# A change to a kernel

A Trainium2 kernel in Tile for eight cores. Each change is traced through the code before it is run; then its result is given, and at the end why.

## The kernel

This version passes the check below. Lines that stand in the diff are not repeated here, as marked.

~~~python
# ... lines 1 to 7 stand in the diff
ALU = mybir.AluOpType
ACT = mybir.ActivationFunctionType
AX = mybir.AxisListType
EPS = 1e-5
DT = 0.125
GROUPS = [list(range(8))]
def input_shard_spec():
    return {"x": (("core_a", "core_b", "hbm"), None, None)}
def kernel(tc, ins, outs):
# ... lines 17 to 27 stand in the diff
        A = st([128, 4, 512], BF, "A")
        X = st([128, 2, 512], BF, "X")
        w1n = st([128, 2, 128], BF, "w1n")
        w2n = st([128, 256], BF, "w2n")
        fcw = st([128, 128], BF, "fcw")
        adj = ins["adj"].rearrange("(p k) m -> p k m", k=4)
        nc.sync.dma_start(A[:, 0:2, :], adj[:, 0:2, :])
        nc.scalar.dma_start(A[:, 2:4, :], adj[:, 2:4, :])
# ... lines 36 to 369 stand in the diff
~~~

## The check

Each version is built for the chip and then run in the instruction-level simulator with its race detector on. The run must end, and the outputs must be finite and agree with the reference within bounds. A version can fail by a data race, a semaphore race, a deadlock, NaN or inf, wrong values, a read of memory that it has not written, or a refusal by the build. The simulator fills memory that was never written with NaN and refuses most reads of bytes that still belong to an earlier tile. Tile gives a tile its slot at its first write; tiles of one tag take their slots in the order in which the code first writes them, while other ready work may be reordered; a deadlock over slots is found when the kernel is built.

## Change 1, to the kernel above

~~~diff
--- before.py
+++ after.py
@@ -1,7 +1,6 @@
 import concourse.bass as bass
 import concourse.tile as tile
 from concourse import mybir
-from concourse.kernels.custom_comms.mesh import tile_mesh_allgather_device
 from math import comb
 BF = mybir.dt.bfloat16
 F32 = mybir.dt.float32
@@ -17,11 +16,14 @@
     nc = tc.nc
     out = outs[0]
     V, S, P, T = nc.vector, nc.scalar, nc.gpsimd, nc.tensor
-    with tc.sbuf_pool(name="c", bufs=1) as sb, tc.psum_pool(name="ps", bufs=4) as ps:
+    with tc.sbuf_pool(name="c", bufs=1) as sb, tc.psum_pool(name="pm", bufs=6) as pm, tc.psum_pool(name="pf", bufs=2) as pf:
         def st(shape, dt, name):
             return sb.tile(shape, dt, name=name)
-        def big(dt=F32):
-            return ps.tile([128, 1024 if dt == F32 else 2048], dt, name="big", tag="big")
+        def bank(dt=F32):
+            return pm.tile([128, 512 if dt == F32 else 1024], dt, name="bank", tag="bank")
+        def fbank(dt=F32):
+            return pf.tile([128, 512 if dt == F32 else 1024], dt, name="fbank", tag="fbank")
+        S.preload_act_table_set("natural_log_exp_and_others")
         wn = st([128, 128], BF, "wn")
         vec = st([8, 128], BF, "vec")
         al = st([128, 4], BF, "al")
@@ -36,334 +38,379 @@
         nc.sync.dma_start(X[:], ins["x"].rearrange("b (p k) d -> p b (k d)", k=4))
         nc.scalar.dma_start(wn[:], ins["L1_gnn_w"][:, :])
         nc.sync.dma_start(w1n[:], ins["L0_gnn_W1"].rearrange("(c p) d -> p c d", c=2))
-        nc.gpsimd.dma_start(al[:], ins["L1_gnn_alpha_train"].rearrange("(p k) -> p k", k=4))
-        nc.gpsimd.dma_start(vec[4:5, :], ins["L1_gnn_d"][:].unsqueeze(0))
-        nc.gpsimd.dma_start(vec[5:6, :], ins["L1_gnn_fc_in_b"][:].unsqueeze(0))
-        nc.gpsimd.dma_start(vec[0:2, :], ins["L0_gnn_g1"].rearrange("(c p) -> c p", c=2))
-        nc.gpsimd.dma_start(vec[2:4, :], ins["L0_gnn_be1"].rearrange("(c p) -> c p", c=2))
-        nc.gpsimd.dma_start(vec[6:7, :], ins["L0_gnn_g2"][:].unsqueeze(0))
-        nc.gpsimd.dma_start(vec[7:8, :], ins["L0_gnn_be2"][:].unsqueeze(0))
+        nc.sync.dma_start(vec[4:5, :], ins["L1_gnn_d"][:].unsqueeze(0))
         nc.scalar.dma_start(fcw[:], ins["L1_gnn_fc_in_w"][:, :])
-        nc.sync.dma_start(w2n[:], ins["L0_gnn_W2"][:, :])
+        nc.sync.dma_start(vec[5:6, :], ins["L1_gnn_fc_in_b"][:].unsqueeze(0))
+        nc.sync.dma_start(vec[0:2, :], ins["L0_gnn_g1"].rearrange("(c p) -> c p", c=2))
+        nc.sync.dma_start(vec[2:4, :], ins["L0_gnn_be1"].rearrange("(c p) -> c p", c=2))
+        nc.sync.dma_start(vec[6:7, :], ins["L0_gnn_g2"][:].unsqueeze(0))
+        nc.sync.dma_start(vec[7:8, :], ins["L0_gnn_be2"][:].unsqueeze(0))
         ident = st([128, 128], BF, "ident")
-        P.memset(ident[:], 1.0)
-        P.affine_select(out=ident[:], in_=ident[:], compare_op=ALU.is_equal, fill=0.0, base=0,
-                        pattern=[[-1, 128]], channel_multiplier=1)
         ones = st([128, 128], BF, "ones")
         V.memset(ones[:], 1.0)
+        P.affine_select(out=ident[:], in_=ones[:], compare_op=ALU.is_equal, fill=0.0, base=0,
+                        pattern=[[-1, 128]], channel_multiplier=1)
+        nc.gpsimd.dma_start(al[:], ins["L1_gnn_alpha_train"].rearrange("(p k) -> p k", k=4))
+        nc.gpsimd.dma_start(w2n[:], ins["L0_gnn_W2"][:, :])
         mones = st([128, 1], BF, "mones")
         V.memset(mones[:], -1.0)
         eps = st([128, 1], F32, "eps")
         V.memset(eps[:], EPS)
+        one1 = st([128, 1], F32, "one1")
+        V.memset(one1[:], 1.0)
         Cb = st([128, 128], BF, "Cb")
         V.tensor_scalar(Cb[:], ident[:], 1.0 / 128, None, ALU.subtract)
         coefs = sorted({comb(k, j) for k in range(8) for j in range(k + 1)})
         sid = {}
         for c in coefs + [9]:
             sid[c] = st([128, 128], BF, f"sid{c}")
-            P.tensor_scalar(sid[c][:], ident[:], DT * c, None, ALU.mult)
-        tp = big(BF)
-        T.transpose(tp[:, 0:128], wn[:], ident[:])
-        T.transpose(tp[:, 128:136], vec[:], ident[0:8, 0:8])
-        T.transpose(tp[:, 256:384], w1n[:, 0, :], ident[:])
-        T.transpose(tp[:, 384:512], w1n[:, 1, :], ident[:])
-        T.transpose(tp[:, 512:640], w2n[:, 0:128], ident[:])
-        T.transpose(tp[:, 640:768], w2n[:, 128:256], ident[:])
-        wT = st([128, 128], BF, "wT")
-        V.tensor_copy(wT[:], tp[:, 0:128])
-        vc = st([128, 8], F32, "vc")
-        V.tensor_copy(vc[:], tp[:, 128:136])
-        w1T = st([128, 256], BF, "w1T")
-        V.tensor_copy(w1T[:], tp[:, 256:512])
-        w2T = st([128, 256], BF, "w2T")
-        V.tensor_copy(w2T[:], tp[:, 512:768])
-        dc = st([128, 1], F32, "dc")
-        V.tensor_scalar(dc[:], vc[:, 4:5], 0.0, 1.0, ALU.max, ALU.min)
-        wTd = st([128, 128], BF, "wTd")
-        V.tensor_scalar(wTd[:], wT[:], dc[:], None, ALU.mult)
-        A4 = A[:].rearrange("p k (q j) -> p k j q", j=4)
-        Ad = st([128, 4, 128], BF, "Ad")
-        for k in range(4):
-            P.affine_select(out=Ad[:, k, :], in_=A4[:, k, k, :], compare_op=ALU.is_equal, fill=0.0, base=0,
-                            pattern=[[-1, 128]], channel_multiplier=1)
-        rs = st([128, 4], F32, "rs")
-        V.tensor_reduce(rs[:], A[:], AX.X, ALU.add)
-        dps = big()
-        for j in range(4):
-            for k in range(4):
-                T.matmul(dps[:, j:j + 1], lhsT=A4[:, k, j, :], rhs=ones[:, 0:1], start=(k == 0), stop=False)
-            T.matmul(dps[:, j:j + 1], lhsT=Ad[:, j, :], rhs=mones[:], start=False, stop=True)
-        AT = st([128, 4, 512], BF, "AT")
-        for h in range(2):
-            at = big(BF)
-            for jj in range(2):
-                j = h * 2 + jj
-                for k in range(4):
-                    o = (jj * 4 + k) * 128
-                    o = jj * 1024 + k * 128
-                    T.transpose(at[:, o:o + 128], A4[:, k, j, :], ident[:])
-                if jj == 0:
-                    V.tensor_copy(AT[:, j, :], at[:, 0:512])
-                else:
-                    S.copy(AT[:, j, :], at[:, 1024:1536])
-        deg = st([128, 4], F32, "deg")
-        V.scalar_tensor_tensor(deg[:], dps[:, 0:4], 1.0, rs[:], ALU.add, ALU.add)
-        sq = st([128, 4], F32, "sq")
-        S.activation(sq[:], deg[:], ACT.Sqrt)
-        dinv = st([128, 4], F32, "dinv")
-        V.reciprocal(dinv[:], sq[:])
-        Xs = st([128, 2, 4, 128], BF, "Xs")
-        Xv = X[:].rearrange("p b (k d) -> p b k d", k=4)
-        dR = st([128, 4, 128], BF, "dR")
-        for k in range(4):
-            V.tensor_scalar(Xs[:, :, k, :], Xv[:, :, k, :], dinv[:, k:k + 1], None, ALU.mult)
-            V.tensor_scalar(dR[:, k, :], ident[:], dinv[:, k:k + 1], None, ALU.mult)
-        drp = big()
-        T.matmul(drp[:, 0:512], lhsT=ones[:], rhs=dR[:].rearrange("p k q -> p (k q)"), start=True, stop=True)
-        drow = st([128, 512], F32, "drow")
-        S.copy(drow[:], drp[:, 0:512])
-        agg = big()
-        for b in range(2):
-            for j in range(4):
-                T.matmul(agg[:, b * 512 + j * 128:b * 512 + (j + 1) * 128], lhsT=Xs[:, b, j, :], rhs=ident[:],
-                         start=(j == 0), stop=False, skip_group_check=True)
-            for j in range(4):
-                T.matmul(agg[:, b * 512:(b + 1) * 512], lhsT=Xs[:, b, j, :], rhs=AT[:, j, :], start=False, stop=(j == 3),
-                         skip_group_check=True)
-        aggT = st([128, 2, 512], BF, "aggT")
-        for b in range(2):
-            V.tensor_tensor(aggT[:, b, :], agg[:, b * 512:(b + 1) * 512], drow[:], ALU.mult)
-        h1 = []
+            V.tensor_scalar(sid[c][:], ident[:], DT * c, None, ALU.mult)
         ex1 = st([128, 2, 3], F32, "ex1")
         V.memset(ex1[:], 1.0)
-        for c in range(2):
-            hp = big()
-            h1.append(hp)
-            bs = st([128, 2, 6], F32, f"bs{c}")
-            for b in range(2):
-                T.matmul(hp[:, b * 512:(b + 1) * 512], lhsT=w1T[:, c * 128:(c + 1) * 128], rhs=aggT[:, b, :],
-                         start=True, stop=True)
-                V.bn_stats(bs[:, b, :], hp[:, b * 512:(b + 1) * 512])
-            V.bn_aggr(ex1[:, c, 1:3], bs[:].rearrange("p b s -> p (b s)"))
-        ev1 = st([128, 8, 6], F32, "ev1")
-        tile_mesh_allgather_device(tc, ev1[:], ex1[:].rearrange("p c s -> p (c s)"), "R p f -> S p R f", replica_groups=GROUPS)
-        mv1 = st([128, 2, 2], F32, "mv1")
-        for c in range(2):
-            V.bn_aggr(mv1[:, c, :], ev1[:, :, 3 * c:3 * c + 3])
-        s1 = st([128, 2], F32, "s1")
-        t1 = st([128, 2], F32, "t1")
-        sd1 = st([128, 2], F32, "sd1")
-        S.activation(sd1[:], mv1[:, :, 1], ACT.Sqrt, bias=eps[:])
-        V.reciprocal(s1[:], sd1[:])
-        V.tensor_tensor(s1[:], s1[:], vc[:, 0:2], ALU.mult)
-        V.tensor_tensor(t1[:], mv1[:, :, 0], s1[:], ALU.mult)
-        V.tensor_tensor(t1[:], vc[:, 2:4], t1[:], ALU.subtract)
-        hT = st([128, 2, 2, 512], BF, "hT")
-        for c in range(2):
-            for b in range(2):
-                S.activation(hT[:, c, b, :], h1[c][:, b * 512:(b + 1) * 512], ACT.Relu, bias=t1[:, c:c + 1], scale=s1[:, c:c + 1])
-        o2 = big()
         ex2 = st([128, 3], F32, "ex2")
         V.memset(ex2[:], 1.0)
-        bs2 = st([128, 2, 6], F32, "bs2")
-        for b in range(2):
+        ev1 = st([128, 8, 6], F32, "ev1")
+        ev2 = st([128, 8, 3], F32, "ev2")
+        GX = st([128, 8, 2, 4, 64], BF, "GX")
+        every = [st([128, 8, 512], BF, f"every{b}") for b in range(2)]
+        pid = nc.tensor.partition_id()
+        with tc.collective(replica_groups=GROUPS, shared_outs=[ev1[:], ev2[:], GX[:], every[0][:], every[1][:]], sems=5) as cc:
+            A4 = A[:].rearrange("p k (q j) -> p k j q", j=4)
+            rs = st([128, 4], F32, "rs")
+            junkA = st([128, 512], BF, "junkA")
+            V.tensor_reduce(rs[:, 0:2], A[:, 0:2, :], AX.X, ALU.add)
+            for k in range(2, 4):
+                S.activation(junkA[:], A[:, k, :], ACT.Copy, accum_out=rs[:, k:k + 1])
+            Ad = st([128, 4, 128], BF, "Ad")
+            dps = bank()
+            for k in range(4):
+                P.affine_select(out=Ad[:, k, :], in_=A4[:, k, k, :], compare_op=ALU.is_equal, fill=0.0, base=0,
+                                pattern=[[-1, 128]], channel_multiplier=1)
+            for j in range(4):
+                for k in range(4):
+                    T.matmul(dps[:, j:j + 1], lhsT=A4[:, k, j, :], rhs=ones[:, 0:1], start=(k == 0), stop=False)
+                T.matmul(dps[:, j:j + 1], lhsT=Ad[:, j, :], rhs=mones[:], start=False, stop=True)
+            AT = st([128, 4, 512], BF, "AT")
+            ats = [bank(BF), bank(BF)]
+            for j in range(4):
+                at = ats[j // 2]
+                for k in range(4):
+                    o = (j % 2) * 512 + k * 128
+                    T.transpose(at[:, o:o + 128], A4[:, k, j, :], ident[:])
+            deg = st([128, 4], F32, "deg")
+            V.scalar_tensor_tensor(deg[:], dps[:, 0:4], 1.0, rs[:], ALU.add, ALU.add)
+            dinv = st([128, 4], F32, "dinv")
+            S.activation(deg[:], deg[:], ACT.Ln)
+            S.activation(dinv[:], deg[:], ACT.Exp, scale=-0.5)
+            V.tensor_copy(AT[:, 0:2, :].rearrange("p j n -> p (j n)"), ats[0][:])
+            S.copy(AT[:, 2, :], ats[1][:, 0:512])
+            S.copy(AT[:, 3, :], ats[1][:, 512:1024])
+            Xs = st([128, 2, 4, 128], BF, "Xs")
+            Xv = X[:].rearrange("p b (k d) -> p b k d", k=4)
+            dR = st([128, 4, 128], BF, "dR")
+            for k in range(4):
+                V.tensor_scalar(Xs[:, :, k, :], Xv[:, :, k, :], dinv[:, k:k + 1], None, ALU.mult)
+            for k in range(4):
+                V.tensor_scalar(dR[:, k, :], ident[:], dinv[:, k:k + 1], None, ALU.mult)
+            tp = fbank(BF)
+            T.transpose(tp[:, 0:128], wn[:], ident[:])
+            T.transpose(tp[:, 256:384], w1n[:, 0, :], ident[:])
+            T.transpose(tp[:, 384:512], w1n[:, 1, :], ident[:])
+            wT = st([128, 128], BF, "wT")
+            w1T = st([128, 256], BF, "w1T")
+            V.tensor_copy(w1T[:], tp[:, 256:512])
+            drp = bank()
+            agg = [bank(), bank()]
+            drow = st([128, 512], F32, "drow")
+            aggT = st([128, 2, 512], BF, "aggT")
+            h1 = {}
+            bs = st([128, 2, 2, 6], F32, "bs")
+            def do_agg(b):
+                for j in range(4):
+                    T.matmul(agg[b][:, j * 128:(j + 1) * 128], lhsT=Xs[:, b, j, :], rhs=ident[:],
+                             start=(j == 0), stop=False, skip_group_check=True)
+                for j in range(4):
+                    T.matmul(agg[b][:], lhsT=Xs[:, b, j, :], rhs=AT[:, j, :], start=False, stop=(j == 3),
+                             skip_group_check=True)
+            def do_w1(b):
+                for c in range(2):
+                    h1[c, b] = bank()
+                    T.matmul(h1[c, b][:], lhsT=w1T[:, c * 128:(c + 1) * 128], rhs=aggT[:, b, :], start=True, stop=True)
+            do_agg(0)
+            T.matmul(drp[:], lhsT=ones[:], rhs=dR[:].rearrange("p k q -> p (k q)"), start=True, stop=True)
+            S.copy(drow[:], drp[:])
+            do_agg(1)
+            V.tensor_tensor(aggT[:, 0, :], agg[0][:], drow[:], ALU.mult)
+            do_w1(0)
+            V.tensor_tensor(aggT[:, 1, :], agg[1][:], drow[:], ALU.mult)
+            do_w1(1)
+            for b in range(2):
+                for c in range(2):
+                    V.bn_stats(bs[:, c, b, :], h1[c, b][:])
             for c in range(2):
-                T.matmul(o2[:, b * 512:(b + 1) * 512], lhsT=w2T[:, c * 128:(c + 1) * 128], rhs=hT[:, c, b, :],
-                         start=(c == 0), stop=(c == 1))
-            V.bn_stats(bs2[:, b, :], o2[:, b * 512:(b + 1) * 512])
-        V.bn_aggr(ex2[:, 1:3], bs2[:].rearrange("p b s -> p (b s)"))
-        ev2 = st([128, 8, 3], F32, "ev2")
-        tile_mesh_allgather_device(tc, ev2[:], ex2[:], "R p f -> S p R f", replica_groups=GROUPS)
-        ab = st([128, 4], F32, "ab")
-        S.activation(ab[:], al[:], ACT.Sigmoid)
-        V.tensor_scalar(ab[:], ab[:], DT * 0.5, None, ALU.mult)
-        G = st([128, 4, 512], BF, "G")
-        G4 = G[:].rearrange("p k (q j) -> p k j q", j=4)
-        for k in range(4):
-            V.tensor_tensor(A4[:, k, k, :], A4[:, k, k, :], ident[:], ALU.subtract)
-            V.tensor_scalar(G[:, k, :], A[:, k, :], ab[:, k:k + 1], None, ALU.mult)
-        GT = [st([128, 4, 512], BF, f"GT{i}") for i in range(3)]
-        for h in range(2):
-            gt = big(BF)
-            for jj in range(2):
-                j = h * 2 + jj
-                for k in range(4):
-                    o = jj * 1024 + k * 128
-                    T.transpose(gt[:, o:o + 128], G4[:, k, j, :], ident[:])
-                if jj == 0:
-                    V.tensor_copy(GT[0][:, j, :], gt[:, 0:512])
+                V.bn_aggr(ex1[:, c, 1:3], bs[:, c].rearrange("p b s -> p (b s)"))
+            inc = cc.remote_dma_broadcast_einops(ev1[:].rearrange("p r f -> p r f"), ex1[:].rearrange("p c s -> p (c s)"),
+                                                 remote_sem=cc.sems[0], repeat="R p f -> S p R f")
+            cc.wait_inc(cc.sems[0], inc, acquire=[ev1[:]])
+            mv1 = st([128, 2, 2], F32, "mv1")
+            for c in range(2):
+                V.bn_aggr(mv1[:, c, :], ev1[:, :, 3 * c:3 * c + 3])
+            T.transpose(tp[:, 128:136], vec[:], ident[0:8, 0:8])
+            T.transpose(tp[:, 512:640], w2n[:, 0:128], ident[:])
+            T.transpose(tp[:, 640:768], w2n[:, 128:256], ident[:])
+            vc = st([128, 8], F32, "vc")
+            V.tensor_copy(vc[:], tp[:, 128:136])
+            w2T = st([128, 256], BF, "w2T")
+            S.copy(w2T[:], tp[:, 512:768])
+            V.tensor_copy(wT[:], tp[:, 0:128])
+            s1 = st([128, 2], F32, "s1")
+            t1 = st([128, 2], F32, "t1")
+            S.activation(s1[:], mv1[:, :, 1], ACT.Ln, bias=eps[:])
+            S.activation(s1[:], s1[:], ACT.Exp, scale=-0.5)
+            V.tensor_tensor(s1[:], s1[:], vc[:, 0:2], ALU.mult)
+            V.tensor_tensor(t1[:], mv1[:, :, 0], s1[:], ALU.mult)
+            V.tensor_tensor(t1[:], t1[:], vc[:, 2:4], ALU.subtract)
+            t1p = st([128, 1], F32, "t1p")
+            V.tensor_scalar(t1p[:], t1[:, 0:1], -1.0, None, ALU.mult)
+            hT = st([128, 2, 2, 512], BF, "hT")
+            o2 = {}
+            bs2 = st([128, 2, 6], F32, "bs2")
+            for b in range(2):
+                S.activation(hT[:, 0, b, :], h1[0, b][:], ACT.Relu, bias=t1p[:], scale=s1[:, 0:1])
+                V.tensor_scalar(hT[:, 1, b, :], h1[1, b][:], s1[:, 1:2], t1[:, 1:2], ALU.mult, ALU.max)
+            for b in range(2):
+                o2[b] = bank()
+                for c in range(2):
+                    T.matmul(o2[b][:], lhsT=w2T[:, c * 128:(c + 1) * 128], rhs=hT[:, c, b, :], start=(c == 0), stop=(c == 1))
+                V.bn_stats(bs2[:, b, :], o2[b][:])
+            V.bn_aggr(ex2[:, 1:3], bs2[:].rearrange("p b s -> p (b s)"))
+            ab = st([128, 4], F32, "ab")
+            S.activation(ab[:], al[:], ACT.Exp, scale=-1.0)
+            V.tensor_scalar(ab[:], ab[:], 1.0, 2.0 / DT, ALU.add, ALU.mult)
+            V.reciprocal(ab[:], ab[:])
+            G = st([128, 4, 512], BF, "G")
+            G4 = G[:].rearrange("p k (q j) -> p k j q", j=4)
+            for k in range(4):
+                V.tensor_tensor(A4[:, k, k, :], A4[:, k, k, :], ident[:], ALU.subtract)
+                V.tensor_scalar(G[:, k, :], A[:, k, :], ab[:, k:k + 1], None, ALU.mult)
+            GT = st([128, 4, 512], BF, "GT")
+            for h in range(2):
+                gt = fbank(BF)
+                for jj in range(2):
+                    for k in range(4):
+                        o = jj * 512 + k * 128
+                        T.transpose(gt[:, o:o + 128], G4[:, k, h * 2 + jj, :], ident[:])
+                if h == 0:
+                    V.tensor_copy(GT[:, 0:2, :].rearrange("p j n -> p (j n)"), gt[:])
                 else:
-                    S.copy(GT[0][:, j, :], gt[:, 1024:1536])
-        for i in range(2):
-            for h in range(2):
-                gp = big()
-                for jj in range(2):
-                    j = h * 2 + jj
-                    for k in range(4):
-                        T.matmul(gp[:, jj * 512:(jj + 1) * 512], lhsT=G4[:, k, j, :], rhs=GT[i][:, k, :],
-                                 start=(k == 0), stop=(k == 3))
-                    if jj == 0:
-                        V.tensor_copy(GT[i + 1][:, j, :], gp[:, 0:512])
-                    else:
-                        S.copy(GT[i + 1][:, j, :], gp[:, 512:1024])
-        wp = big()
-        T.matmul(wp[:, 0:128], lhsT=wT[:], rhs=wTd[:], start=True, stop=True)
-        D = st([128, 128], BF, "D")
-        V.scalar_tensor_tensor(D[:], wp[:, 0:128], DT, sid[1][:], ALU.mult, ALU.subtract)
-        Pb = st([128, 9, 128], BF, "Pb")
-        Pf = st([128, 9, 128], F32, "Pf")
-        V.tensor_copy(Pb[:, 0, :], Cb[:])
-        V.tensor_copy(Pf[:, 0, :], Cb[:])
-        for k in range(8):
-            pp = big()
-            T.matmul(pp[:, 0:128], lhsT=D[:], rhs=Pb[:, k, :], start=True, stop=True)
-            V.tensor_tensor(Pf[:, k + 1, :], pp[:, 0:128], Pf[:, k, :], ALU.add)
-            V.tensor_copy(Pb[:, k + 1, :], Pf[:, k + 1, :])
-        fcs = {}
-        fbs = st([128, 9, 3], BF, "fbs")
-        V.memset(fbs[:], 0.0)
-        for j in range(9):
-            c = comb(8, j)
-            if c not in fcs:
-                fcs[c] = st([128, 128], BF, f"fcs{c}")
-                P.tensor_scalar(fcs[c][:], fcw[:], float(c), None, ALU.mult)
-            V.tensor_scalar(fbs[:, j, j % 3:j % 3 + 1], vc[:, 5:6], float(c), None, ALU.mult)
-        M = st([128, 9, 128], BF, "M")
-        vr = st([3, 3, 256], BF, "vr")
-        for i in range(3):
-            mp = big()
-            for jj in range(3):
-                j = 3 * i + jj
-                o = mp[:, jj * 128:(jj + 1) * 128]
-                T.matmul(o, lhsT=fcs[comb(8, j)][:], rhs=Pb[:, 8 - j, :], start=(jj == 0), stop=(j == 8), skip_group_check=True)
-                for q in range(0, 8 - j):
-                    cc = comb(q + j, j)
-                    if j == 0 and q == 0:
-                        cc = 9
-                    T.matmul(o, lhsT=sid[cc][:], rhs=Pb[:, q, :], start=False, stop=(q == 7 - j), skip_group_check=True)
-                T.matmul(mp[0:3, 512:640], lhsT=fbs[:, j, :], rhs=Pb[:, 8 - j, :], start=(jj == 0), stop=(jj == 2))
-            V.tensor_copy(M[:, 3 * i:3 * i + 3, :], mp[:, 0:384].rearrange("p (j e) -> p j e", j=3))
-            for b in range(2):
-                V.tensor_copy(vr[:, i, b * 128:(b + 1) * 128], mp[0:3, 512:640])
-        sel = st([128, 3, 3], BF, "sel")
-        V.memset(sel[:], 0.0)
-        V.memset(sel[:, 0, 0:1], 1.0 / 128)
-        V.memset(sel[:, 1, 1:2], 1.0)
-        V.memset(sel[:, 2, 2:3], 1.0)
-        ones5 = st([128, 512], BF, "ones5")
-        V.memset(ones5[:], 1.0)
-        grp = big()
-        T.matmul(grp[0:3, 0:512], lhsT=sel[:, 0, :], rhs=ones5[:], start=True, stop=False)
-        for i in range(2):
-            for j in range(4):
-                T.matmul(grp[0:3, 0:512], lhsT=sel[:, i + 1, :], rhs=GT[i][:, j, :], start=False, stop=(i == 1 and j == 3))
-        gr = st([3, 512], BF, "gr")
-        V.tensor_copy(gr[:], grp[0:3, 0:512])
-        xT = st([128, 2, 512], BF, "xT")
-        xtp = big(BF)
-        for b in range(2):
-            for k in range(4):
-                T.transpose(xtp[:, b * 1024 + k * 128:b * 1024 + (k + 1) * 128], Xv[:, b, k, :], ident[:])
-            V.tensor_copy(xT[:, b, :], xtp[:, b * 1024:b * 1024 + 512])
-        mv2 = st([128, 2], F32, "mv2")
-        V.bn_aggr(mv2[:], ev2[:])
-        s2 = st([128, 1], F32, "s2")
-        t2 = st([128, 1], F32, "t2")
-        sd2 = st([128, 1], F32, "sd2")
-        S.activation(sd2[:], mv2[:, 1:2], ACT.Sqrt, bias=eps[:])
-        V.reciprocal(s2[:], sd2[:])
-        V.tensor_tensor(s2[:], s2[:], vc[:, 6:7], ALU.mult)
-        V.tensor_tensor(t2[:], mv2[:, 0:1], s2[:], ALU.mult)
-        V.tensor_tensor(t2[:], vc[:, 7:8], t2[:], ALU.subtract)
-        Cs = st([128, 128], BF, "Cs")
-        V.tensor_scalar(Cs[:], Cb[:], s2[:], None, ALU.mult)
-        tb = st([128, 2, 128], BF, "tb")
-        V.tensor_scalar(tb[:, 0, :], ones[:], t2[:], None, ALU.mult)
-        V.tensor_scalar(tb[:, 1, :], tb[:, 0, :], -1.0, t2[:], ALU.mult, ALU.add)
-        wsp = big()
-        for c in range(2):
-            T.matmul(wsp[:, c * 128:(c + 1) * 128], lhsT=w2n[:, c * 128:(c + 1) * 128], rhs=Cs[:], start=(c == 0), stop=True,
-                     skip_group_check=True)
-        w2s = st([128, 256], BF, "w2s")
-        V.tensor_copy(w2s[:], wsp[:, 0:256])
-        z = big()
-        for bank in range(2):
-            first = True
-            for hl in range(2):
-                for g in range(4):
-                    T.matmul(z[:, bank * 512 + g * 128:bank * 512 + (g + 1) * 128], lhsT=tb[:, hl, :], rhs=Cb[:], start=first, stop=False,
-                             skip_group_check=True)
-                    first = False
-            for kk in range(2):
-                k = bank * 2 + kk
-                for b in range(2):
-                    o = z[:, k * 256 + b * 128:k * 256 + (b + 1) * 128]
-                    T.matmul(o, lhsT=xT[:, b, k * 128:(k + 1) * 128], rhs=Cb[:], start=False, stop=False, skip_group_check=True)
-                    for c in range(2):
-                        T.matmul(o, lhsT=hT[:, c, b, k * 128:(k + 1) * 128], rhs=w2s[:, c * 128:(c + 1) * 128], start=False,
-                                 stop=(c == 1), skip_group_check=True)
-        def layernorm(zp, dst, nm):
-            ss = st([128, 8], F32, f"ss{nm}")
-            junk = st([128, 8, 128], F32, f"junk{nm}")
-            for g in range(8):
-                S.activation(junk[:, g, :], zp[:, g * 128:(g + 1) * 128], ACT.Square, accum_out=ss[:, g:g + 1])
-            sdv = st([128, 8], F32, f"sdv{nm}")
-            S.activation(sdv[:], ss[:], ACT.Sqrt, bias=eps[:], scale=1.0 / 128)
-            rst = st([128, 8], F32, f"rst{nm}")
-            V.reciprocal(rst[:], sdv[:])
-            for g in range(8):
-                V.tensor_scalar(dst(g), zp[:, g * 128:(g + 1) * 128], rst[:, g:g + 1], None, ALU.mult)
-        y = st([128, 8, 128], BF, "y")
-        layernorm(z, lambda g: y[:, g, :], "a")
-        U = st([128, 3, 2, 512], BF, "U")
-        ytp = big(BF)
-        for b in range(2):
-            for k in range(4):
-                T.transpose(ytp[:, b * 1024 + k * 128:b * 1024 + (k + 1) * 128], y[:, k * 2 + b, :], ident[:])
-            V.tensor_copy(U[:, 0, b, :], ytp[:, b * 1024:b * 1024 + 512])
-        for i in range(2):
-            up = big()
-            for b in range(2):
-                for j in range(4):
-                    T.matmul(up[:, b * 512:(b + 1) * 512], lhsT=y[:, j * 2 + b, :], rhs=GT[i][:, j, :], start=(j == 0), stop=(j == 3))
-                if b == 0:
-                    V.tensor_copy(U[:, i + 1, b, :], up[:, 0:512])
-                else:
-                    S.copy(U[:, i + 1, b, :], up[:, 512:1024])
-        zprev = None
-        for stage in (2, 1, 0):
-            zp = big()
-            for bank in range(2):
-                first = True
-                for kk in range(2):
-                    k = bank * 2 + kk
-                    T.matmul(zp[:, k * 256:(k + 1) * 256], lhsT=gr[:, k * 128:(k + 1) * 128], rhs=vr[:, stage, :], start=first, stop=False,
-                             skip_group_check=True)
-                    first = False
-                for kk in range(2):
-                    k = bank * 2 + kk
-                    for b in range(2):
-                        for i in range(3):
-                            T.matmul(zp[:, k * 256 + b * 128:k * 256 + (b + 1) * 128], lhsT=U[:, i, b, k * 128:(k + 1) * 128],
-                                     rhs=M[:, 3 * stage + i, :], start=False,
-                                     stop=(zprev is None and i == 2), skip_group_check=True)
-            if zprev is not None:
+                    S.copy(GT[:, 2:4, :].rearrange("p j n -> p (j n)"), gt[:])
+            gs = st([128, 2, 4, 64], BF, "gs")
+            for i in range(2):
+                gp = fbank()
                 for j in range(4):
                     for k in range(4):
-                        T.matmul(zp[:, k * 256:(k + 1) * 256], lhsT=GT[2][:, j, k * 128:(k + 1) * 128], rhs=zprev[:, j, :], start=False,
-                                 stop=(j == 3), skip_group_check=True)
-            if stage:
-                zprev = st([128, 4, 256], BF, f"Z{stage}")
-                for k in range(4):
-                    if k % 2 == 0:
-                        V.tensor_copy(zprev[:, k, :], zp[:, k * 256:(k + 1) * 256])
-                    else:
-                        S.copy(zprev[:, k, :], zp[:, k * 256:(k + 1) * 256])
-        o_sb = st([128, 2, 4, 128], BF, "o_sb")
-        layernorm(zp, lambda g: o_sb[:, g % 2, g // 2, :], "b")
-        every = st([128, 8, 1024], BF, "every")
-        tile_mesh_allgather_device(tc, every[:], o_sb[:].rearrange("p b k d -> p (b k d)"), "R p f -> S p R f", replica_groups=GROUPS)
-        ov = out.rearrange("r (p k) d -> p r (k d)", k=4)
-        ev = every[:].rearrange("p r (b f) -> p (r b) f", b=2)
-        nc.sync.dma_start(ov[:, 0:8, :], ev[:, 0:8, :])
-        nc.scalar.dma_start(ov[:, 8:16, :], ev[:, 8:16, :])
+                        rhs = GT[:, k, bass.ds(pid * 64, 64)] if i == 0 else gs[:, 0, k, :]
+                        T.matmul(gp[:, j * 64:(j + 1) * 64], lhsT=G4[:, k, j, :], rhs=rhs, start=(k == 0), stop=(k == 3))
+                S.copy(gs[:, i, :, :].rearrange("p j c -> p (j c)"), gp[:, 0:256])
+            inc = cc.remote_dma_broadcast_einops(GX[:].rearrange("p r i j c -> p r (i j c)"), gs[:].rearrange("p i j c -> p (i j c)"),
+                                                 remote_sem=cc.sems[1], repeat="R p f -> S p R f")
+            cc.wait_inc(cc.sems[1], inc, acquire=[GX[:]])
+            inc = cc.remote_dma_broadcast_einops(ev2[:], ex2[:], remote_sem=cc.sems[2], repeat="R p f -> S p R f")
+            cc.wait_inc(cc.sems[2], inc, acquire=[ev2[:]])
+            xT = st([128, 2, 512], BF, "xT")
+            xtp = fbank(BF)
+            for b in range(2):
+                for k in range(4):
+                    T.transpose(xtp[:, b * 512 + k * 128:b * 512 + (k + 1) * 128], Xv[:, b, k, :], ident[:])
+            S.copy(xT[:].rearrange("p b n -> p (b n)"), xtp[:])
+            z = [bank(), bank()]
+            for b in range(2):
+                for k in range(4):
+                    T.matmul(z[b][:, k * 128:(k + 1) * 128], lhsT=xT[:, b, k * 128:(k + 1) * 128], rhs=Cb[:], start=(k == 0), stop=False,
+                             skip_group_check=True)
+            dc = st([128, 1], F32, "dc")
+            V.tensor_scalar(dc[:], vc[:, 4:5], 0.0, 1.0, ALU.max, ALU.min)
+            wTd = st([128, 128], BF, "wTd")
+            V.tensor_scalar(wTd[:], wT[:], dc[:], None, ALU.mult)
+            wp = fbank()
+            T.matmul(wp[:, 0:128], lhsT=wT[:], rhs=wTd[:], start=True, stop=True)
+            D = st([128, 128], BF, "D")
+            V.scalar_tensor_tensor(D[:], wp[:, 0:128], DT, sid[1][:], ALU.mult, ALU.subtract)
+            Pb = st([128, 9, 128], BF, "Pb")
+            Pf = st([128, 9, 128], F32, "Pf")
+            V.tensor_copy(Pb[:, 0, :], Cb[:])
+            V.tensor_copy(Pf[:, 0, :], Cb[:])
+            for k in range(8):
+                pp = fbank()
+                T.matmul(pp[:, 0:128], lhsT=D[:], rhs=Pb[:, k, :], start=True, stop=True)
+                V.tensor_tensor(Pf[:, k + 1, :], pp[:, 0:128], Pf[:, k, :], ALU.add)
+                V.tensor_copy(Pb[:, k + 1, :], Pf[:, k + 1, :])
+            fcs = {}
+            fbs = st([128, 9, 9], BF, "fbs")
+            V.memset(fbs[:], 0.0)
+            for j in range(9):
+                c = comb(8, j)
+                if c not in fcs:
+                    fcs[c] = st([128, 128], BF, f"fcs{c}")
+                    V.tensor_scalar(fcs[c][:], fcw[:], float(c), None, ALU.mult)
+                V.tensor_scalar(fbs[:, j, j:j + 1], vc[:, 5:6], float(c), None, ALU.mult)
+            M = st([128, 9, 128], BF, "M")
+            for i in (2, 1, 0):
+                mp = fbank()
+                for jj in range(3):
+                    j = 3 * i + jj
+                    o = mp[:, jj * 128:(jj + 1) * 128]
+                    T.matmul(o, lhsT=fcs[comb(8, j)][:], rhs=Pb[:, 8 - j, :], start=(jj == 0), stop=(j == 8), skip_group_check=True)
+                    for q in range(0, 8 - j):
+                        cq = comb(q + j, j)
+                        if j == 0 and q == 0:
+                            cq = 9
+                        T.matmul(o, lhsT=sid[cq][:], rhs=Pb[:, q, :], start=False, stop=(q == 7 - j), skip_group_check=True)
+                S.copy(M[:, 3 * i:3 * i + 3, :].rearrange("p j e -> p (j e)"), mp[:, 0:384])
+            vp = fbank()
+            for j in range(9):
+                T.matmul(vp[0:9, 0:128], lhsT=fbs[:, j, :], rhs=Pb[:, 8 - j, :], start=(j == 0), stop=(j == 8))
+            vr = st([9, 128], BF, "vr")
+            S.copy(vr[:], vp[0:9, 0:128])
+            def gx(i, j, k):
+                return GX[:, 2 * k:2 * k + 2, i, j, :]
+            gc = st([128, 4, 9], BF, "gc")
+            V.memset(gc[:], 1.0)
+            def matvec(lh, src, dst, n):
+                p = fbank()
+                for k in range(4):
+                    for j in range(4):
+                        T.matmul(p[:, k * n:(k + 1) * n], lhsT=lh(j, k), rhs=gc[:, j, src:src + n], start=(j == 0), stop=(j == 3))
+                S.copy(gc[:, :, dst:dst + n], p[:, 0:4 * n].rearrange("p (k n) -> p k n", k=4))
+            matvec(lambda j, k: GT[:, j, k * 128:(k + 1) * 128], 0, 1, 1)
+            matvec(lambda j, k: GT[:, j, k * 128:(k + 1) * 128], 1, 2, 1)
+            matvec(lambda j, k: gx(1, j, k), 0, 3, 3)
+            matvec(lambda j, k: gx(1, j, k), 3, 6, 3)
+            gr = st([9, 512], BF, "gr")
+            grp = fbank(BF)
+            for k in range(4):
+                T.transpose(grp[0:9, k * 128:(k + 1) * 128], gc[:, k, :], ident[:])
+            S.copy(gr[:], grp[0:9, 0:512])
+            mv2 = st([128, 2], F32, "mv2")
+            with tc.high_priority():
+                V.bn_aggr(mv2[:], ev2[:])
+                s2 = st([128, 1], F32, "s2")
+                t2 = st([128, 1], F32, "t2")
+                S.activation(s2[:], mv2[:, 1:2], ACT.Ln, bias=eps[:])
+                S.activation(s2[:], s2[:], ACT.Exp, scale=-0.5)
+                V.tensor_tensor(s2[:], s2[:], vc[:, 6:7], ALU.mult)
+                Cs = st([128, 128], BF, "Cs")
+                V.tensor_scalar(Cs[:], Cb[:], s2[:], None, ALU.mult)
+                V.tensor_tensor(t2[:], mv2[:, 0:1], s2[:], ALU.mult)
+                V.tensor_tensor(t2[:], vc[:, 7:8], t2[:], ALU.subtract)
+                tb = st([128, 2, 128], BF, "tb")
+                V.tensor_scalar(tb[:, 0, :], ones[:], t2[:], None, ALU.mult)
+                V.tensor_scalar(tb[:, 1, :], tb[:, 0, :], -1.0, t2[:], ALU.mult, ALU.add)
+                wsp = bank()
+                for c in range(2):
+                    T.matmul(wsp[:, c * 128:(c + 1) * 128], lhsT=w2n[:, c * 128:(c + 1) * 128], rhs=Cs[:], start=(c == 0), stop=True,
+                             skip_group_check=True)
+                w2s = st([128, 256], BF, "w2s")
+                S.copy(w2s[:], wsp[:, 0:256])
+                Cb4 = Cb[:].unsqueeze(1).to_broadcast([128, 4, 128])
+                for b in range(2):
+                    for hl in range(2):
+                        T.matmul(z[b][:], lhsT=tb[:, hl, :], rhs=Cb4, start=False, stop=False, skip_group_check=True)
+                    for k in range(4):
+                        for c in range(2):
+                            T.matmul(z[b][:, k * 128:(k + 1) * 128], lhsT=hT[:, c, b, k * 128:(k + 1) * 128], rhs=w2s[:, c * 128:(c + 1) * 128],
+                                     start=False, stop=(c == 1), skip_group_check=True)
+            def layernorm(zp, dst, nm):
+                ss = st([128, 4], F32, f"ss{nm}")
+                mv = st([128, 2, 2], F32, f"mv{nm}")
+                b6 = st([128, 2, 6], F32, f"b6{nm}")
+                junk = st([128, 2, 128], F32, f"junk{nm}")
+                rst = st([128, 4], F32, f"rst{nm}")
+                for g in range(2):
+                    S.activation(junk[:, g, :], zp[:, g * 128:(g + 1) * 128], ACT.Square, accum_out=ss[:, g:g + 1])
+                    V.bn_stats(b6[:, g, :], zp[:, (g + 2) * 128:(g + 3) * 128])
+                for g in range(2):
+                    V.bn_aggr(mv[:, g, :], b6[:, g, :])
+                S.activation(rst[:, 0:2], ss[:, 0:2], ACT.Ln, bias=eps[:], scale=1.0 / 128)
+                S.activation(rst[:, 2:4], mv[:, :, 1], ACT.Ln, bias=eps[:])
+                S.activation(rst[:], rst[:], ACT.Exp, scale=-0.5)
+                for g in range(2):
+                    V.tensor_scalar(dst(g), zp[:, g * 128:(g + 1) * 128], rst[:, g:g + 1], None, ALU.mult)
+                    S.activation(dst(g + 2), zp[:, (g + 2) * 128:(g + 3) * 128], ACT.Copy, scale=rst[:, g + 2:g + 3])
+            y = st([128, 2, 4, 128], BF, "y")
+            U = st([128, 3, 2, 512], BF, "U")
+            for b in range(2):
+                with tc.high_priority():
+                    layernorm(z[b], lambda g: y[:, b, g, :], f"a{b}")
+            Zp = {}
+            for b in range(2):
+                Zp[0, b] = fbank()
+                for k in range(4):
+                    T.matmul(Zp[0, b][:, k * 128:(k + 1) * 128], lhsT=gr[:, k * 128:(k + 1) * 128], rhs=vr[:], start=(k == 0), stop=False,
+                             skip_group_check=True)
+            def do_u(i, b):
+                up = bank()
+                for j in range(4):
+                    rhs = GT[:, j, :] if i == 1 else GX[:, :, 0, j, :]
+                    T.matmul(up[:], lhsT=y[:, b, j, :], rhs=rhs, start=(j == 0), stop=(j == 3))
+                if i == 1:
+                    V.tensor_copy(U[:, i, b, :], up[:])
+                else:
+                    S.copy(U[:, i, b, :], up[:])
+            def do_yT(b):
+                yp = bank(BF)
+                for k in range(4):
+                    T.transpose(yp[:, k * 128:(k + 1) * 128], y[:, b, k, :], ident[:])
+                V.tensor_copy(U[:, 0, b, :], yp[:, 0:512])
+            Zs = {}
+            def do_m(stage, b):
+                if stage:
+                    Zp[stage, b] = bank()
+                zp = Zp[stage, b]
+                for k in range(4):
+                    for i in range(3):
+                        T.matmul(zp[:, k * 128:(k + 1) * 128], lhsT=U[:, i, b, k * 128:(k + 1) * 128], rhs=M[:, 3 * stage + i, :],
+                                 start=(stage > 0 and k == 0 and i == 0), stop=(stage == 2 and i == 2), skip_group_check=True)
+            def do_app(stage, b):
+                zp = Zp[stage, b]
+                for j in range(4):
+                    for k in range(4):
+                        T.matmul(zp[:, k * 128:(k + 1) * 128], lhsT=gx(1, j, k), rhs=Zs[stage + 1, b][:, j, :], start=False, stop=(j == 3),
+                                 skip_group_check=True)
+            def evac(stage, b):
+                zp = Zp[stage, b]
+                zs = Zs[stage, b] = st([128, 4, 128], BF, f"Z{stage}{b}")
+                V.tensor_copy(zs[:, 0:2, :].rearrange("p k e -> p (k e)"), zp[:, 0:256])
+                S.copy(zs[:, 2:4, :].rearrange("p k e -> p (k e)"), zp[:, 256:512])
+            o_sb = [st([128, 4, 128], BF, f"o_sb{b}") for b in range(2)]
+            ov = out.rearrange("(r b) (p k) d -> p r b (k d)", b=2, k=4)
+            def finish(b):
+                with tc.high_priority():
+                    layernorm(Zp[0, b], lambda g: o_sb[b][:, g, :], f"b{b}")
+                inc = cc.remote_dma_broadcast_einops(every[b][:], o_sb[b][:].rearrange("p k d -> p (k d)"),
+                                                     remote_sem=cc.sems[3 + b], repeat="R p f -> S p R f")
+                cc.wait_inc(cc.sems[3 + b], inc, acquire=[every[b][:]])
+                nc.sync.dma_start(ov[:, 0:4, b, :], every[b][:, 0:4, :])
+                nc.scalar.dma_start(ov[:, 4:8, b, :], every[b][:, 4:8, :])
+            do_u(1, 0)
+            do_yT(0)
+            do_u(2, 0)
+            do_u(1, 1)
+            do_m(2, 0)
+            evac(2, 0)
+            do_yT(1)
+            do_u(2, 1)
+            do_m(1, 0)
+            do_app(1, 0)
+            evac(1, 0)
+            do_m(2, 1)
+            evac(2, 1)
+            do_m(0, 0)
+            do_app(0, 0)
+            finish(0)
+            do_m(1, 1)
+            do_app(1, 1)
+            evac(1, 1)
+            do_m(0, 1)
+            do_app(0, 1)
+            finish(1)
~~~

### Trace

1. The diff in order.
 - Import of `tile_mesh_allgather_device` goes.
 - Pool `ps` (4 tiles of two banks) becomes `pm` (6 banks, tag `bank`) and `pf` (2 banks, tag `fbank`); a table preload is added.
 - Loads move: `vec` rows to sync, `w2n` to gpsimd; `ident` is now cut from `ones`.
 - All remaining work sits in `tc.collective(..., sems=5) as cc`, with shared `ev1`, `ev2`, `GX`, `every[0]`, `every[1]`.
 - Square roots become Ln and Exp; the c=1 half of `hT` uses mult/max; the G powers are split by columns over cores; bias rows become 9 powers in `gc`; the tail runs per batch `b`.

2. Loads and early names. `P.affine_select(out=ident[:], in_=ones[:]...)` follows `V.memset(ones[:], 1.0)`, so its source is written. HWDGE cannot cast, so would `vec` on sync need a cast? `vec` is BF, as are `X`, `w1n` and the former `w2n` on sync; the input dtypes of the 1-D parameters are not printed. Nothing printed shows a mismatch. All eight `vec` rows are loaded: 0:2, 2:4, 4, 5, 6, 7.

3. PSUM space: 6 + 2 tiles of 2 KiB fill exactly the 8 banks. BF tiles hold 1024 elements; `at[:, o:o+128]` has o from 0 (j=0,k=0) through 640 (j=1,k=1) to 896, ending at 1024. Every F32 matmul writes at most 512 columns.

4. Slots of `bank`, by first write: `dps`, `ats[0]`, `ats[1]`, `agg[0]`, `drp`, `agg[1]` take six. Can `h1[0,0]` get one? `dps` ends at the `deg` op, whose inputs `dps` and `rs` need no later bank; the `ats` end at the AT copies, `drp` at `S.copy(drow...)`. The four `h1` follow, and each `agg` ends at its `aggT`, which needs none of the later tiles. `o2[0]` and `o2[1]` make six live at most. `h1` ends with the `hT` ops, before `o2` is computed, so `z[0]`, `z[1]` and `wsp` find slots. In the tail, `up`, `yp` and `Zp[1..2]` are emptied by copies that need no later bank. No cycle.

5. Slots of `fbank`: `tp` is held until `vc`, `w2T` and `wT` are copied, which happens after local transposes. `gt` h=0 has the other slot; h=1 waits for a release. `gp`, `xtp`, `wp`, eight `pp`, three `mp`, `vp`, four `p` and `grp` each have a copy or add that needs no later fbank. `Zp[0,0]` and `Zp[0,1]` come last and hold both to the end. That closes.

6. Accumulation bits. The Trainium skill, on PSUM, says a first matmul clears the bits of the whole bank, and later unflagged ones overwrite where clear, add where set. `agg[b]`: start at j=0 only, j=1..3 overwrite their columns, then the AT terms add. `z[b]`: start at k=0, all four blocks written, then `tb` with `Cb4` (4×128 = 512 columns) adds, then `w2s` adds. `Zp[0,b]`: start at k=0 of the `gr` product; `do_m(0,...)` has `stage > 0` false, so it adds. Stages 1 and 2 start at k=0,i=0; k=3,i=0 finds clear bits and overwrites. `matvec` restarts per k only after the earlier block is complete, so clearing its bits costs nothing.

7. Does the mult/max form break values? `t1 = mean*s1 - be`. For c=0 `bias=t1p` is −t1, giving relu(h·s1 − t1). For c=1, max(h·s1, t1) is relu(h·s1 − t1) + t1. The surplus is constant per feature and equal on all cores, so `o2` shifts by a constant per partition; the batch mean in `mv2` holds the same shift and `t2 = be2 - mean*s2` removes it, since `z` uses the same `hT`. Variance is unchanged. The offset cancels.

8. Column split. Core r computes `gp[:, j*64:...] = sum_k G4[:,k,j,:]^T GT[:,k,64r:64r+64]`, the old GT[1] columns; i=1 applies the same to `gs[:,0]`, the old GT[2]. The broadcast places rank r at `GX[:, r]`. `gx(1,j,k)` reads ranks 2k and 2k+1: k=0 columns 0–127, k=1 128–255, k=3 384–511. `pid*64` peaks at 448+64 = 512, in bounds. `do_u(2,b)` reads `GX[:, :, 0, j, :]`, 8×64 = 512 columns, old GT[1]. The indices agree.

9. Bias rows. `gc` column 0 is 1; columns 1 and 2 come from GT; 3..5 from the cube on 0..2; 6..8 from the cube on 3..5. The old code applied stage 2's rows twice by the cube, stage 1's once: the same powers. `fbs[:, j, j:j+1]` puts bias j in row j of `vp`. `gr` and `vr` both have 9 partitions.

10. Other formulas. `ab` is 1/((1+e^-al)·2/DT) = DT/2·sigmoid. `dinv` is deg^-0.5. In `layernorm`, groups 2 and 3 use variance rather than mean square; `zp` is centred by `Cb`, so both agree. `rs` columns 2,3 are accumulator outputs in F32. Each Vector op takes one PSUM tensor, e.g. `agg[0][:]` with SBUF `drow`. GpSimd touches only SBUF.

11. Semaphores: the five exchanges use `cc.sems[0]`, `[1]`, `[2]`, `[3]`, `[4]` once each, and each wait takes its own `inc`. No increment can satisfy another's wait. Sources `ex1`, `gs`, `ex2`, `o_sb[b]` are not rewritten after sending. Destinations are each received once and named in `shared_outs`; every reader comes after a wait with `acquire`. How entry and exit are ordered lies inside `tc.collective`, which is not printed.

12. Could a wait block a send? Every core issues in the order ev1, GX, ev2, every[0], every[1], and each send needs only earlier receipts. `finish(0)`'s output DMA on scalar may hold later ACT work for b=1, but peers' b=0 sends do not need that work.

13. Names: `cc` no longer collides, the binomial being `cq`; the old loop name `bank` is gone; `st` names carry suffixes a0, a1, b0, b1 and Z20, Z21, Z10, Z11. Lambdas with `b` are called at once.

14. Weighing: no printed line yields a failure. The riskiest access is the dynamic read `GT[:, k, bass.ds(pid * 64, 64)]` with the remote write of `GX`; the bound of 512 and `cc.wait_inc(cc.sems[1], inc, acquire=[GX[:]])` close it. Remaining doubt is over builder acceptance and the unseen collective. A pass is expected.

Verdict before the run: it passes the check (chance of passing: 77 in 100).

### Result

The version was refused by the build.

~~~text
AssertionError: matmul: the stationary operand (lhsT) lowers to [[4096, 128], [512, 2], [1, 64]], which must be a [K, M] pattern with exactly one free dimension (got 3 dims including the partition dim); slice or rearrange lhsT so its free dims merge (the compiler back end: "RHS AP can only have one free dimension")
~~~

## Trying a fix

The message refuses a stationary operand with two free dimensions. Its pattern is `gx(1, j, k)`: in `GX`, [128, 8, 2, 4, 64], one partition holds 8·2·4·64 = 4096 elements and one rank 2·4·64 = 512. The slice `GX[:, 2 * k:2 * k + 2, i, j, :]` therefore takes two ranks 512 apart, each a run of 64, and 512 is not 64, so they cannot merge. The change set this off by splitting columns over ranks and returning that slice from `gx`; the third `matvec` is its first use as `lhsT`. The fourth `matvec` and `do_app` have the same slip. A repair must give each `lhsT` a pattern whose free dims merge into one. Copying the cube locally mends all three uses and leaves the exchange's layout alone. Splitting each matmul by rank would instead put outputs on half the partitions.

~~~diff
--- before.py
+++ after.py
@@ -273,6 +273,9 @@
             vr = st([9, 128], BF, "vr")
             S.copy(vr[:], vp[0:9, 0:128])
-            def gx(i, j, k):
-                return GX[:, 2 * k:2 * k + 2, i, j, :]
+            G3 = st([128, 4, 512], BF, "G3")
+            for j in range(4):
+                V.tensor_copy(G3[:, j, :].rearrange("p (r c) -> p r c", r=8), GX[:, :, 1, j, :])
+            def gx(j, k):
+                return G3[:, j, k * 128:(k + 1) * 128]
             gc = st([128, 4, 9], BF, "gc")
             V.memset(gc[:], 1.0)
@@ -285,6 +288,6 @@
             matvec(lambda j, k: GT[:, j, k * 128:(k + 1) * 128], 0, 1, 1)
             matvec(lambda j, k: GT[:, j, k * 128:(k + 1) * 128], 1, 2, 1)
-            matvec(lambda j, k: gx(1, j, k), 0, 3, 3)
-            matvec(lambda j, k: gx(1, j, k), 3, 6, 3)
+            matvec(gx, 0, 3, 3)
+            matvec(gx, 3, 6, 3)
             gr = st([9, 512], BF, "gr")
             grp = fbank(BF)
@@ -376,5 +379,5 @@
                 for j in range(4):
                     for k in range(4):
-                        T.matmul(zp[:, k * 128:(k + 1) * 128], lhsT=gx(1, j, k), rhs=Zs[stage + 1, b][:, j, :], start=False, stop=(j == 3),
+                        T.matmul(zp[:, k * 128:(k + 1) * 128], lhsT=gx(j, k), rhs=Zs[stage + 1, b][:, j, :], start=False, stop=(j == 3),
                                  skip_group_check=True)
             def evac(stage, b):
~~~

Every `gx` block is now one run of 128 columns, with ranks 2k and 2k+1 side by side as before. `G3` adds 4 KiB per partition, and its copies read `GX` after the wait with `acquire`. Moving operands such as `Cb4` and `GX[:, :, 0, j, :]` still have two free dimensions; the message restricts only the stationary one. They come later in the build, so a second refusal or a fault seen only at run time may be hidden. Chance of passing: 77 in 100.

The patched version passed the check.

The build had stopped at one operand; the other `gx` uses have the same pattern, and the patch changed all three. The pass bears out that the `gx` slice was the fault, and shows that `Cb4` and `GX[:, :, 0, j, :]` are accepted as moving operands; it was not run on a chip. The patch cures the fault for the check. It gives up reading the cube straight from `GX`: four Vector copies and 4 KiB per partition come between. Ordering `GX` with the rank inside `j` would be another place, untested.

## Why change 1 failed

The rule comes from the build's message: `lhsT` must be a [K, M] pattern with exactly one free dimension, so its columns must share one step. Before the change the cube was held whole on every core, and `lhsT=GT[2][:, j, k * 128:(k + 1) * 128]` was one run. `lhsT=G4[:, k, j, :]` is strided, but its 128 columns share one step, so it was accepted in both versions.

On a chip. The build refuses this version, so no program exists and nothing reaches a chip.

The trace in hindsight. Step 8 is right about the indices but stopped too early. It checked which ranks `gx(1,j,k)` reads and closed with "The indices agree", but never wrote out the steps of that slice or asked which matmul operand it feeds. Step 14 is the false step: it says "no printed line yields a failure", yet the printed `gx` and its use as `lhsT` do. It also named the dynamic read of `GT` as the riskiest access and left "builder acceptance" as a general doubt, without testing the new operand. The patched version keeps that dynamic read and passes.

Step 12's conclusion stands: `cc.wait_inc` by default executes nothing and holds no engine; this core's later accesses of the acquired buffers wait, such as the output DMA that the step names.

To carry over. When a change gives a matmul a new `lhsT` slice, such as one of a gathered, rank-major buffer, write the slice's [step, count] list and check that its free dims merge into one; correct indices do not show that.
